# A change to a kernel

A Trainium2 kernel in raw Bass. Each change is traced through the code before it is run; then its result is given, and at the end why.

## The inputs

From the reference program:

~~~python
kernel_name = 'mk_adaln_d1_jaxref_r8_40161d'
_drawn_inputs = setup_inputs
def setup_inputs(seed: int=0):
    np.random.seed(seed)
    _w = jnp.asarray
    def _L0_attn_setup():
        import jax, jax.numpy as jnp
        import numpy as np
        B, L, E, H = (4, 128, 128, 16)
        D = E // H
        SPARSITY = 0.4
        NEG_INF = jnp.float32(-1e+30)
        key = jax.random.key(seed)
        ks = jax.random.split(key, 8)
        s = 0.02
        return {'hidden_states': jax.random.normal(ks[0], (B, L, E), jnp.float32), 'qkv_w': jax.random.normal(ks[1], (3 * E, E), jnp.float32) * s, 'qkv_b': jax.random.normal(ks[2], (3 * E,), jnp.float32) * s, 'r_w1': jax.random.normal(ks[3], (E // 4, E), jnp.float32) * s, 'r_b1': jax.random.normal(ks[4], (E // 4,), jnp.float32) * s, 'r_w2': jax.random.normal(ks[5], (H, E // 4), jnp.float32) * s, 'r_b2': jax.random.normal(ks[6], (H,), jnp.float32) * s}
    _L0_attn_in = _L0_attn_setup()
    def _L0_ffn_setup():
        import jax, jax.numpy as jnp
        import numpy as np
        B, T, D, E = (4, 128, 128, 8)
        HD = 4 * D
        key = jax.random.key(seed)
        k1, k2, k3, k4 = jax.random.split(key, 4)
        std = 0.5 * D ** (-0.5)
        bound = 3.0 ** 0.5 * std
        x = jax.random.normal(k1, (B, T, D), dtype=jnp.float32)
        router_w = jax.random.normal(k2, (E, D), dtype=jnp.float32) * 0.02
        expert_fc = jax.random.uniform(k3, (E, D, HD), dtype=jnp.float32, minval=-bound, maxval=bound)
        expert_proj = jax.random.normal(k4, (E, D, HD), dtype=jnp.float32) * 0.02
        return {'x': x, 'router_w': router_w, 'expert_fc': expert_fc, 'expert_proj': expert_proj}
    _L0_ffn_in = _L0_ffn_setup()
    _L0_c = _w((lambda *s: np.random.randn(*s).astype(np.float32) * 0.05)(1, 128))
    _L0_wmod = _w((lambda *s: np.random.randn(*s).astype(np.float32) * 0.05)(128, 6 * 128) * 128 ** (-0.5))
    _d = {'L0_attn_hidden_states': _L0_attn_in['hidden_states'], 'L0_attn_qkv_w': _L0_attn_in['qkv_w'], 'L0_attn_qkv_b': _L0_attn_in['qkv_b'], 'L0_attn_r_w1': _L0_attn_in['r_w1'], 'L0_attn_r_b1': _L0_attn_in['r_b1'], 'L0_attn_r_w2': _L0_attn_in['r_w2'], 'L0_attn_r_b2': _L0_attn_in['r_b2'], 'L0_ffn_router_w': _L0_ffn_in['router_w'], 'L0_ffn_expert_fc': _L0_ffn_in['expert_fc'], 'L0_ffn_expert_proj': _L0_ffn_in['expert_proj'], 'L0_c': _L0_c, 'L0_wmod': _L0_wmod}
    _x0 = _d['L0_attn_hidden_states']
    _d['L0_attn_hidden_states'] = jax.random.normal(jax.random.fold_in(jax.random.key(seed), 1), (1, 2048, 128), dtype=_x0.dtype)
    del _x0
    return _d
def setup_inputs(seed=0):
    import zlib
    import numpy as np
    out = dict(_drawn_inputs(seed))
    spreads = {}
    factors = {'L0_attn_qkv_w': 8.0,
     'L0_attn_qkv_b': 8.0,
     'L0_attn_r_w1': 8.0,
     'L0_attn_r_b1': 8.0,
     'L0_attn_r_w2': 8.0}
    for name, (base, spread) in spreads.items():
        noise = np.random.default_rng([zlib.crc32(name.encode()), seed]).standard_normal(out[name].shape)
        drawn = base * np.exp(spread * noise) if base else spread * noise
        out[name] = jnp.asarray(drawn.astype(out[name].dtype))
    for name, factor in factors.items():
        out[name] = (out[name] * factor).astype(out[name].dtype)
    return out
~~~

## The kernel

This version passes the check below. Parts that the changes do not touch are left out, as marked.

~~~python
import itertools
from contextlib import ExitStack
import concourse.bass as bass
from concourse import mybir
P = 128
F32 = mybir.dt.float32
BF16 = mybir.dt.bfloat16
FP16 = mybir.dt.float16
I32 = mybir.dt.int32
U32 = mybir.dt.uint32
ALU = mybir.AluOpType
ACT = mybir.ActivationFunctionType
AX = mybir.AxisListType
L = 2048
E = 128
H = 16
D = E // H
KEEP = int(L * 0.4)
NT = L // P
NP = H // 2
# ... lines 21 to 24 left out
BLOCKS = 7
STEPS = 13
# ... lines 27 to 29 left out
PARTS = 3
KROWS = 6 * D
SROWS = KROWS + PARTS
KTCOLS = 7 * P
HALF = P // 2
CODES = 2 * BLOCKS
NQ = 4
CHUNK = L // NQ
NCH = NP * NQ
UPC = 16
# ... lines 40 to 46 stand in the diff
    order = [(0, qt, f, 0) for qt in range(4) for f in range(2)]
    order += [(1, qt, f, 0) for qt in range(2) for f in range(2)]
    order += [(0, qt, f, 1) for qt in range(4) for f in range(2)]
    order += [(1, qt, f, 1) for qt in range(2) for f in range(2)]
    order += [(1, qt, f, e) for qt in range(2, 4) for f in range(2) for e in (1, 0)]
    return order + [(n, qt, f, e) for n in range(2, NCH) for qt in range(4) for f in range(2) for e in (1, 0)]
ORDER = unit_order()
NU = len(ORDER)
LAST = [max(u for u in range(NU) if ORDER[u][0] == n) for n in range(NCH)]
def ring_table():
    ring = [("unit", u) for u in range(LEAD)]
    for n in range(NCH):
        for j in range(UPC):
            if j == TURN_AFTER and n % NQ == 1 and n // NQ + 1 < NP:
                ring.append(("turn", n // NQ + 1))
            if LEAD + UPC * n + j < NU:
                ring.append(("unit", LEAD + UPC * n + j))
    return ring
RING_USE = ring_table()
RING_AT = {use: pos for pos, use in enumerate(RING_USE)}
NE = 8
HD = 4 * E
SLOT_TILES = NT + NE
ROUNDS = 11
CHUNKS = 8
CT = L // CHUNKS
def constants():
    import numpy as np
    p = np.arange(P)
    cols = {}
    cols["ident"] = np.eye(P)
    cols["same_head"] = (p[:, None] % H == p[None, :] % H)
    cols["before"] = (p[:, None] % H == p[None, :] % H) & (p[:, None] // H < p[None, :] // H)
# ... lines 80 to 87 stand in the diff
        add[:, i, 7:] = 2 * i + 1
        add[:, i, 6] = np.where(p < REM, 2 * i, np.where(p >= GAP, 2 * i + 1, 1 << 20))
    cols["row_add"] = add.reshape(P, -1)
    cols["shift"] = (np.where(p % H % 2 == 0, 0, GAP) - 1.0 - NOT_KEPT)[:, None]
    holds = ((p < REM) | (p >= GAP))
    cols["holds"] = holds[:, None]
    cols["sum_groups"] = (p[:, None] % 32 == np.arange(32)[None, :])
    cols["number"] = P * np.arange(NT)[None, :] + p[:, None]
    cols["lower"] = (p[:, None] < p[None, :])
    cols["expert"] = np.broadcast_to(np.repeat(np.arange(NE), NT) - NE, (P, NE * NT))
    cols["slot_tile"] = np.broadcast_to(np.repeat(np.arange(SLOT_TILES), NE), (P, SLOT_TILES * NE))
    st = np.zeros((ROUNDS + 1, 4))
    for r in range(ROUNDS):
        st[r] = np.arange(4) * (2.0 ** -4) * 4.0 ** -r
    cols["steps"] = np.broadcast_to(st.reshape(1, -1), (P, 4 * (ROUNDS + 1)))
    at, n = {}, 0
    for k, v in cols.items():
        at[k] = (n, n + v.shape[1])
        n += v.shape[1]
    table = np.concatenate([np.asarray(v, np.float32) for v in cols.values()], axis=1)
    return np.ascontiguousarray(table), at
def build(nc, x, w_q, w_kv, b_q, b_kv, w_r1, b_r1, w_r2, b_r2, c_col, wmod, w_route, w_fc, w_proj, const, out):
    _, at = constants()
# ... lines 111 to 114 left out
    with ExitStack() as ctx:
        def sb(name, shape, dt=F32):
            return ctx.enter_context(nc.sbuf_tensor(name, shape, dt))
        def ps(name, shape, dt=F32):
            return ctx.enter_context(nc.psum_tensor(name, shape, dt))
        def sem(name):
            return ctx.enter_context(nc.semaphore(name))
# ... lines 122 to 151 left out
        QP = sb("QP", [P, PARTS, L], BF16)
        WE = sb("WE", [P, NE, 2 * HD])
# ... lines 154 to 165 left out
        need = sb("need", [P, 2])
        lo_of = sb("lo_of", [P, H, NT], FP16)
        key_of = sb("key_of", [P, H, NT], FP16)
# ... lines 169 to 175 stand in the diff
        KR = sb("KR", [P, 2, 2, STEPS, D])
        KS = sb("KS", [P, 2, STEPS, 64], BF16)
        RS = sb("RS", [P, 2, P], BF16)
        VS = sb("VS", [P, 2, STEPS, 32])
# ... lines 180 to 183 left out
        tile_max = sb("tile_max", [P, 2, UPC])
        NM = sb("NM", [P, 2, PARTS, 4])
        NMB = NM[:, :, :, :].rearrange("p e a t -> p (e a t)").bitcast(BF16)
        MT = sb("MT", [2 * PARTS * 4, 2, P], BF16)
        PR = sb("PR", [P, KSTEPS, 1024])
        flat = PR[:, :, :].rearrange("p k c -> p (k c)")
# ... lines 190 to 205 left out
        zeros = sb("zeros", [P, E + 1])
# ... lines 207 to 231 left out
        WFC, WPROJ = WB[:, :, 0:HD], WB[:, :, HD:]
        ST = ps("ST", [P, 2, 1024])
        SC = ps("SC", [P, RING, 512])
        OP = ps("OP", [P, 512])
        MP, MI = SC[:, 1, :], SC[:, 2, :]
        def bank(pos):
# ... lines 238 to 243 stand in the diff
            if n == NCH - 1:
                return SC[:, 0, 0:P]
            return ST[:, (KSTEPS * (n + 1) + 3) % 2, 640:640 + P]
        def cc(name):
            a, b = at[name]
            return C[:, a:b]
        ident, same_head, before = cc("ident"), cc("same_head"), cc("before")
        token, row_add, steps = cc("token"), cc("row_add"), cc("steps")
        const_in = sem("const_in")
        w_in = sem("w_in")
        bias_in = sem("bias_in")
        kv_ready = sem("kv_ready")
# ... lines 256 to 267 stand in the diff
        scattered = sem("scattered")
        slots_in = sem("slots_in")
        added = sem("added")
        slots_zero = sem("slots_zero")
        wr2_zero = sem("wr2_zero")
        pool_step = sem("pool_step")
# ... lines 274 to 281 stand in the diff
        prep_ready = sem("prep_ready")
# ... lines 283 to 289 stand in the diff
        slot_ready = sem("slot_ready")
        owner_ready = sem("owner_ready")
        y_ready = sem("y_ready")
# ... lines 293 to 300 left out
        h1_done = sem("h1_done")
        h1_ready = sem("h1_ready")
        logit_done = sem("logit_done")
# ... lines 304 to 309 stand in the diff
        kt_ready = sem("kt_ready")
        otr_done = sem("otr_done")
        o_copied = sem("o_copied")
# ... lines 313 to 330 left out
        search_dve = sem("search_dve")
        search_pe = sem("search_pe")
        sel_pe = sem("sel_pe")
# ... lines 334 to 342 stand in the diff
        kt_even = sem("kt_even")
        s_filled = sem("s_filled")
# ... lines 345 to 361 left out
        kv_t = kv_dram.rearrange("(t p h) d -> p t (h d)", p=P, h=H)
        @block.sync
        def _(sp):
            for g in range(4):
                sp.dma_start(X[:, 4 * g:4 * g + 4, :], x_t[:, 4 * g:4 * g + 4, :]).then_inc(x_in[g], 16)
                if g == 1:
                    sp.dma_start(C[:, :], const).then_inc(const_in, 16)
            for dst, src in ((WR1, w_r1), (WR2S, w_r2), (BR1, b_r1), (BR2, b_r2), (WQ, w_q), (WKV, w_kv), (BQ, b_q),
                             (WROUTE, w_route)):
                sp.dma_start(dst[:, :], src).then_inc(w_in, 16)
            sp.dma_start(BG[:, :, :, :], b_kv).then_inc(bias_in, 16)
            for g in range(4):
                sp.wait_ge(kv_ready, 2 * g + 2)
                sp.dma_start(kv_t[:, 4 * g:4 * g + 4, :], KV[:, 4 * g:4 * g + 4, :]).then_inc(kv_out, 16)
# ... lines 376 to 386 stand in the diff
                    for row, k in ((0, 3), (3, 2), (5, 1)):
                        sp.dma_start(QS[64 * e + D * row:64 * e + D * (row + k), i % 2, :],
                                     src[0:D * k, :]).then_inc([qs_even, qs_odd][i % 2], 16)
            def m_rows(n):
                c = n % NQ
                sp.wait_ge(mt_ready, n + 1)
                for e in range(2):
                    dst = QS[64 * e + KROWS:64 * e + SROWS, n // NQ % 2, CHUNK * c:CHUNK * (c + 1)]
                    sp.dma_start(dst.rearrange("a (t q) -> a t q", q=P), MT[12 * e:12 * e + 12, n % 2, :])\
                        .then_inc(mrow, 16)
# ... lines 397 to 402 stand in the diff
                    load_q(n // NQ + 1)
                if n + 1 < NCH:
                    m_rows(n + 1)
            sp.wait_ge(x2_ready, 2 + 3)
            sp.dma_start(out_t, X2).then_inc(out_in, 16)
            sp.wait_ge(scattered, 16 * NT)
            sp.dma_start(HS[:, :, :], slots_dram.rearrange("(t p) e -> p t e", p=P)).then_inc(slots_in, 16)
            sp.wait_ge(added, 16 * SLOT_TILES)
            sp.wait_ge(slots_zero, 16)
        @block.gpsimd
        def _(pool):
            next_step = itertools.count(1).__next__
            nc.gpsimd.memset(WR2[:, :, :], 0.0).then_inc(wr2_zero, 1)
            nc.gpsimd.memset(zeros[:, 0:E], 0.0).then_inc(wr2_zero, 1)
            nc.gpsimd.memset(zeros[:, E:E + 1], float(1 << 20)).then_inc(wr2_zero, 1)
            nc.gpsimd.memset(KS[:, :, :, :], 0.0).then_inc(pool_step, 1)
            nc.gpsimd.memset(VS[:, :, :, :], 0.0).then_inc(pool_step, 1)
# ... lines 420 to 434 left out
            for b in range(2):
                nc.gpsimd.memset(KS[:, b, 0:12, KROWS:SROWS], 1.0).then_inc(pool_step, 1)
                pool.wait_ge(pool_step, next_step())
                nc.gpsimd.tensor_copy(KS[:, b, 12, KROWS:SROWS], holds.to_broadcast([P, PARTS])).then_inc(pool_step, 1)
                pool.wait_ge(pool_step, next_step())
                nc.gpsimd.memset(VS[:, b, 0:12:2, D:D + 1], 1.0).then_inc(pool_step, 1)
                pool.wait_ge(pool_step, next_step())
                nc.gpsimd.memset(VS[:, b, 1:12:2, 16 + D:16 + D + 1], 1.0).then_inc(pool_step, 1)
                pool.wait_ge(pool_step, next_step())
                nc.gpsimd.tensor_copy(VS[0:64, b, 12, D:D + 1], holds[0:64, :]).then_inc(pool_step, 1)
                pool.wait_ge(pool_step, next_step())
                nc.gpsimd.tensor_copy(VS[64:128, b, 12, 16 + D:16 + D + 1], holds[64:128, :]).then_inc(pool_step, 1)
                pool.wait_ge(pool_step, next_step())
            nc.gpsimd.tensor_copy(place16[:, :, :], cc("place").rearrange("p (q a) -> p q a", a=1)
                                  .to_broadcast([P, HALF, NT])).then_inc(place_ready, 1)
# ... lines 450 to 453 left out
            def gathers(i, tiles=range(STEPS), fetched=gathered):
                pool.wait_ge(idx_ready, i + 1)
                if i >= 2:
                    pool.wait_ge(v_ready, i)
                    pool.wait_ge(o_norm, 2 * (i - 2))
                for s in tiles:
                    pool.indirect_dma_start(
                        G[:, i % 2, slot_of(s), :], None, kv_dram,
                        bass.IndirectOffsetOnAxis(ap=idx[:, i, s:s + 1].bitcast(U32), axis=0),
                        bounds_check=L * H - 1, oob_is_err=False).then_inc(fetched, 16)
            def prep(i):
                b = i % 2
                pool.wait_ge(gathered, 16 * (STEPS * i))
# ... lines 467 to 490 left out
            def prep_v(i):
# ... lines 492 to 495 left out
                if i >= 2:
                    pool.wait_ge(pv_done, 4 * NQ * (i - 1))
                nc.gpsimd.tensor_copy(VS[:, b, 0:12:2, 0:D], G[:, b, 0:12:2, D:2 * D]).then_inc(v_step, 1)
                pool.wait_ge(v_step, 3 * i + 1)
                nc.gpsimd.tensor_copy(VS[:, b, 1:12:2, 16:16 + D], G[:, b, 1:12:2, D:2 * D]).then_inc(v_step, 1)
                pool.wait_ge(v_step, 3 * i + 2)
                nc.gpsimd.tensor_copy(VS[0:64, b, 12, 0:D], G[0:64, b, 12, D:2 * D]).then_inc(v_step, 1)
# ... lines 503 to 505 left out
            def weighted(i):
                pool.wait_ge(rec_ready, i + 1)
                pool.wait_ge(v_ready, min(i + 3, NP))
                for e in range(2):
                    nc.gpsimd.tensor_tensor(AT[:, :, 2 * D * i + D * e:2 * D * i + D * (e + 1)],
                                            OTS[:, i % 2, :, 16 * e:16 * e + D],
                                            REC[:, i % 2, :, e:e + 1].to_broadcast([P, NT, D]), ALU.mult)\
                        .then_inc(o_norm, 1)
# ... lines 514 to 529 left out
            pool.wait_ge(o_norm, 2 * (NP - 1))
# ... lines 531 to 548 left out
        def _(act):
# ... lines 550 to 563 left out
            for g in range(4):
                act.wait_ge(xt_done, g + 1)
                nc.scalar.activation(HT[:, 512 * g:512 * g + 512], ST[:, g // 2, 512 * (g % 2):512 * (g % 2) + 512],
# ... lines 567 to 570 left out
            nc.scalar.activation(H1[:, :], SC[:, 0, :], ACT.Relu, bias=BR1[:, 0:1]).then_inc(h1_ready, 1)
            act.wait_ge(logit_done, 1)
            nc.scalar.activation(logit_sigmoid[:, :], SC[:, 1, 0:CT], ACT.Sigmoid, bias=BR2[:, 0:1]).then_inc(score0, 1)
            act.wait_ge(score0, 1)
            nc.scalar.activation(raw_score[:, :], logit_sigmoid[:, :], ACT.Sigmoid).then_inc(score0, 1)
            for n in range(NT // 2):
                act.wait_ge(kv_done, n + 1)
                nc.scalar.activation(KV[:, 2 * n:2 * n + 2, :].rearrange("p t c -> p (t c)"),
                                     [OP[:, :], MI][n % 2], ACT.Copy).then_inc(kv_ready, 1)
            act.wait_ge(warm, 1)
            nc.scalar.activation(warmed[:, 0:1], ccol[:, :], ACT.Exp).then_inc(warm, 1)
            for part in range(PARTS):
                for g in range(4):
                    act.wait_ge(q_done, 4 * part + g + 1)
# ... lines 585 to 590 stand in the diff
            def copy_mt(n):
                act.wait_ge(mtr_done, n + 1)
                if n >= 2:
                    act.wait_ge(mrow, 32 * (n - 1))
                nc.scalar.activation(MT[:, n % 2, :], turned_m(n), ACT.Copy).then_inc(mt_ready, 1)
            def copy_kt(i):
                act.wait_ge(ktr_done, i)
                nc.scalar.activation(KT[:, i % 2, :], bank16(RING_AT["turn", i])[:, 0:KTCOLS], ACT.Copy)\
                    .then_inc(kt_ready, 1)
            def copy_o(n):
                act.wait_ge(pv_done, 4 * (n + 1))
                if n >= 1:
                    act.wait_ge(otr_done, n)
                nc.scalar.activation(OS[:, :], OP[:, :], ACT.Copy).then_inc(o_copied, 1)
            def copy_ot(n):
                i, c = n // NQ, n % NQ
                act.wait_ge(otr_done, n + 1)
                if i >= 2:
                    act.wait_ge(o_norm, 2 * (i - 1))
                nc.scalar.activation(OTS[:, i % 2, 4 * c:4 * c + 4, :].rearrange("p t c -> p (t c)"), turned_o(n),
                                     ACT.Copy).then_inc(ot_ready, 1)
            def weights(n, k, weighed):
                act.wait_ge(st_filled, KSTEPS * n + k + 1)
                if n >= 1:
                    act.wait_ge(pv_done, 4 * (n - 1) + weighed)
                cols = 512 if k == 3 else 1024
                nc.scalar.activation(PR[:, k, 0:cols], ST[:, (KSTEPS * n + k) % 2, 0:cols], ACT.Exp,
                                     scale=float(D) ** -0.5).then_inc(exp_done, 1)
            copy_mt(0)
            for n in range(NCH):
# ... lines 621 to 628 left out
                if n >= 1:
                    act.wait_ge(otr_done, n)
# ... lines 631 to 653 left out
            for q in range((SLOT_TILES + 3) // 4):
                n = min(4, SLOT_TILES - 4 * q)
                act.wait_ge(hst_done, q + 1)
                nc.scalar.activation(HT[:, 512 * q:512 * q + P * n], ST[:, q % 2, 0:P * n],
                                     ACT.Identity, bias=mod_col[:, 3:4], scale=one_cb[:, 0:1])\
                    .then_inc(hst_ready, 1)
            def squared_relu(n, b):
# ... lines 661 to 663 left out
                nc.scalar.activation(RL[:, b, :], SC[:, b, :], ACT.Relu).then_inc(relu_done, 1)
# ... lines 665 to 672 left out
        def _(dve):
            v = nc.vector
            next_step = itertools.count(1).__next__
            v.memset(ones[:, :], 1.0).then_inc(dve_step, 1)
# ... lines 677 to 682 stand in the diff
                dve.wait_ge(x_in[g], 16)
                for t in range(4 * g, 4 * g + 4):
# ... lines 685 to 688 left out
            def normalize1(g):
# ... lines 690 to 692 left out
                for t in range(4 * g, 4 * g + 4):
                    v.tensor_scalar(XN[:, t, :], X[:, t, :], mv[:, t, 0:1], rstd[:, t:t + 1], ALU.subtract,
                                    ALU.mult).then_inc(xn_ready, 1)
# ... lines 696 to 698 left out
            v.tensor_tensor(silu[:, :], ccol[:, :], csig[:, :], ALU.mult).then_inc(dve_step, 1)
            dve.wait_ge(dve_step, next_step())
            v.tensor_scalar(silu_b[:, :], ones[:, :], silu[:, 0:1], None, ALU.mult).then_inc(silu_ready, 1)
# ... lines 702 to 707 left out
            v.tensor_copy(mod_col[:, :], OP[:, 0:6]).then_inc(mod_ready, 1)
# ... lines 709 to 715 left out
            v.tensor_scalar(gsign[:, :, :].rearrange(g2), g_ps, 0.0, 2.0, ALU.is_ge, ALU.mult).then_inc(dve_step, 1)
            dve.wait_ge(dve_step, next_step())
            v.tensor_scalar(gneg[:, :, :].rearrange(g2), g_ps, -1.0, 0.25, ALU.mult, ALU.max).then_inc(dve_step, 1)
# ... lines 719 to 731 left out
            v.tensor_copy(lowerb[:, :], cc("lower")).then_inc(dve_step, 1)
# ... lines 733 to 735 left out
            v.tensor_scalar(minusb[:, :], ident, -1.0, None, ALU.mult).then_inc(init_dve, 1)
# ... lines 737 to 742 left out
            for r in range(ROUNDS):
# ... lines 744 to 754 left out
                v.scalar_tensor_tensor(candidate[:, r + 1, :], reached[:, r:r + 1].to_broadcast([P, 4]),
                                       2.0 ** -4 * 4.0 ** -r, next_from[:, r, :], ALU.mult, ALU.add).then_inc(dve_step, 1)
                dve.wait_ge(dve_step, next_step())
            T = candidate[:, ROUNDS, 0:1]
# ... lines 759 to 772 left out
            v.tensor_scalar(need[:, 0:1], offsets[:, 2:3], -1.0, float(KEEP), ALU.mult, ALU.add).then_inc(dve_step, 1)
# ... lines 774 to 776 left out
            v.scalar_tensor_tensor(W1[:, :], SE[:, :], need[:, 1:2], ties[:, :], ALU.is_le, ALU.mult)\
# ... lines 778 to 785 left out
            v.scalar_tensor_tensor(W1[:, :], W4[:, :], cc("shift"), W2[:, :], ALU.add, ALU.mult)\
# ... lines 787 to 792 left out
            v.tensor_single_scalar(lo_int[:, :], place_int[:, :], HALF - 1, ALU.bitwise_and).then_inc(dve_step, 1)
            dve.wait_ge(dve_step, next_step())
            v.tensor_single_scalar(key_int[:, :], place_int[:, :], 6, ALU.logical_shift_right).then_inc(dve_step, 1)
            dve.wait_ge(dve_step, next_step())
            v.tensor_copy(lo_of[:, :, :].rearrange("p h t -> p t h"), lo_int[:, :].rearrange("p (t h) -> p t h", h=H))\
# ... lines 798 to 820 stand in the diff
                for e in range(2):
                    h = 2 * i + e
                    v.tensor_tensor(A1[:, i % 2, e, :, :], place16[:, :, :],
# ... lines 824 to 842 stand in the diff
                def rep(ap, n):
                    return ap.rearrange("p s (a d) -> p s a d", a=1).to_broadcast([P, count, n, D])
                def stack(c, n):
                    return KS[:, 0, tiles, D * c:D * (c + n)].rearrange("p s (a d) -> p s a d", a=n)
                k, k1, k2 = G[:, 0, tiles, 0:D], KR[:, 0, 0, tiles, :], KR[:, 0, 1, tiles, :]
                v.tensor_tensor(G[:, 0, tiles, :], G[:, 0, tiles, :], BG[:, 0, tiles, :], ALU.add).then_inc(k_first, 1)
                dve.wait_ge(k_first, first + 1)
                v.tensor_copy(stack(0, 3), rep(k, 3)).then_inc(k_first, 1)
                dve.wait_ge(k_first, first + 2)
                v.tensor_tensor(k1, k, KS[:, 0, tiles, 0:D], ALU.subtract).then_inc(k_first, 1)
                dve.wait_ge(k_first, first + 3)
                v.tensor_copy(stack(3, 2), rep(k1, 2)).then_inc(k_first, 1)
                dve.wait_ge(k_first, first + 4)
                v.tensor_tensor(k2, k1, KS[:, 0, tiles, 3 * D:4 * D], ALU.subtract).then_inc(k_first, 1)
                dve.wait_ge(k_first, first + 5)
# ... lines 858 to 860 left out
            prep(slice(0, 13, 2), EARLY, gathered_early, 0, k_first)
# ... lines 862 to 865 left out
            v.tensor_copy(KT[0:64, 0, :], SC[0:64, 1, :].bitcast(BF16)[:, 0:KTCOLS]).then_inc(kt_even, 1)
# ... lines 867 to 870 left out
                v.tensor_reduce(tile_max[:, n % 2, at_col:at_col + 1], bank(RING_AT["unit", u])[:, 0:410 - f], AX.X,
                                ALU.max).then_inc(s_reduced, 1)
            def split_max(n, step):
                part = NMB.rearrange("p (e a t w) -> p e a t w", e=2, a=PARTS, w=2)[:, :, :, :, 1]
# ... lines 875 to 880 left out
                elif step == 1:
                    dve.wait_ge(m_chain, 2 * n + 1)
                    v.tensor_tensor(NM[:, :, 1, :], NM[:, :, 0, :], part[:, :, 0, :], ALU.subtract).then_inc(m_chain, 1)
                else:
                    dve.wait_ge(m_chain, 2 * n + 2)
                    v.tensor_tensor(NM[:, :, 2, :], NM[:, :, 1, :], part[:, :, 1, :], ALU.subtract).then_inc(m_split, 1)
            def reciprocal(i):
                dve.wait_ge(ot_ready, NQ * (i + 1))
                if i >= 2:
                    dve.wait_ge(o_norm, 2 * (i - 1))
                v.reciprocal(REC[:, i % 2, :, :], OTS[:, i % 2, :, D::16]).then_inc(rec_ready, 1)
            def units(first, last):
# ... lines 893 to 900 left out
            for n in range(NCH):
                first = LEAD + UPC * n
# ... lines 903 to 914 left out
            v.tensor_copy(XN2[:, :, E:E + 1], cc("number").rearrange("p (t a) -> p t a", a=1)).then_inc(tail_step, 1)
            dve.wait_ge(tail_step, next_tail())
            def last_pair(g):
                ts = slice(4 * g, 4 * g + 4)
                dve.wait_ge(ot_ready, NCH - NQ + g + 1)
                v.reciprocal(REC[:, 1, ts, :], OTS[:, 1, ts, D::16]).then_inc(tail_step, 1)
                dve.wait_ge(tail_step, next_tail())
                for e in range(2):
                    c0 = E - 2 * D + D * e
                    v.tensor_tensor(AT[:, ts, c0:c0 + D], OTS[:, 1, ts, 16 * e:16 * e + D],
                                    REC[:, 1, ts, e:e + 1].to_broadcast([P, 4, D]), ALU.mult).then_inc(tail_step, 1)
                    last = next_tail()
                dve.wait_ge(tail_step, last)
                v.tensor_tensor(GAT[:, ts, last_heads], AT[:, ts, last_heads],
                                gate[:, 0:1, last_heads].to_broadcast([P, 4, 2 * D]), ALU.mult).then_inc(tail_step, 1)
# ... lines 930 to 939 left out
            def normalize2(g):
# ... lines 941 to 943 left out
                for t in range(4 * g, 4 * g + 4):
                    v.tensor_scalar(XN2[:, t, 0:E], X2[:, t, :], mv[:, t, 0:1], rstd[:, t:t + 1], ALU.subtract,
                                    ALU.mult).then_inc(xn2_ready, 1)
# ... lines 947 to 965 left out
            v.tensor_tensor(te(LE[:, 2, :]), te(LE[:, 1, :]), bc(LM[:, 2, :]), ALU.mult).then_inc(tail_step, 1)
# ... lines 967 to 969 left out
            v.tensor_tensor(te(LE[:, 3, :]), te(LE[:, 2, :]), bc(LM[:, 3, :]), ALU.is_equal).then_inc(tail_step, 1)
            dve.wait_ge(tail_step, next_tail())
            expert = cc("expert").rearrange("p (e t) -> p t e", e=NE)
            v.tensor_tensor(te(LE[:, 4, :]), te(LE[:, 3, :]), expert, ALU.mult).then_inc(tail_step, 1)
# ... lines 974 to 982 left out
            v.tensor_copy(TOT[:, :, :].rearrange("p e t -> p (e t)"), OP[:, P:2 * P]).then_inc(tail_step, 1)
            dve.wait_ge(tail_step, next_tail())
            v.tensor_tensor_scan(CUM[:, 1:], ones[:, 0:NE * NT], TOT[:, :, :].rearrange("p e t -> p (e t)"), 0.0,
                                 ALU.mult, ALU.add).then_inc(tail_step, 1)
# ... lines 987 to 1014 left out
            v.tensor_tensor(SLB[:, :, :], SLC[:, :, :], OH[:, :, :], ALU.mult).then_inc(tail_step, 1)
# ... lines 1016 to 1020 left out
            v.tensor_tensor(TE[:, :, :], cc("slot_tile").rearrange("p (s e) -> p s e", e=NE),
                            EN[:, 3:4, :].to_broadcast([P, SLOT_TILES, NE]), ALU.is_ge).then_inc(tail_step, 1)
# ... lines 1023 to 1027 left out
            dve.wait_ge(we_in, 32)
# ... lines 1029 to 1043 left out
            def gated_result(n, b):
                dve.wait_ge(down_done, n + 1)
                v.tensor_tensor(YS[:, bass.ds(n, 1), :].rearrange("p a e -> p (a e)"), ST[:, b, 0:E], gate[:, 1, :],
                                ALU.mult).then_inc(y_ready, 1)
# ... lines 1048 to 1063 left out
        def _(pe):
            mm = nc.tensor.matmul
# ... lines 1066 to 1086 left out
            mm(SC[:, 1, 0:CT], WR2[:, 1, :], H1[:, CT:2 * CT], start=False, stop=True).then_inc(logit_done, 1)
# ... lines 1088 to 1099 left out
            def q_rest(part, g):
                pe.wait_ge(q_ready, 4 * (part - 1) + g + 1)
                mm(ST[:, g // 2, 512 * (g % 2):512 * (g % 2) + 512], minusb[:, :], QP[:, part - 1, 512 * g:512 * g + 512],
                   start=False, stop=True, skip_group_check=True).then_inc(q_done, 1)
            pe.wait_ge(score0, 2)
            pe.wait_ge(init_dve, 2)
            for r in range(ROUNDS):
                pe.wait_ge(search_dve, 3 * (r + 1))
                mm(SC[:, r % 2, 0:3], same_head16[:, :], counts[:, r, :], start=True, stop=True).then_inc(search_pe, 1)
# ... lines 1109 to 1113 left out
            mm(MP[:, 0:2], before, totals[:, :], start=True, stop=True)
            mm(MP[:, 2:4], same_head, totals[:, :], start=True, stop=True).then_inc(pos_done, 1)
# ... lines 1116 to 1119 left out
            for u in range(2):
                last = nc.tensor.transpose(MP[:, P * u:P * u + P], W5[:, P * u:P * u + P], ident)
            last.then_inc(pos_done, 1)
# ... lines 1123 to 1142 stand in the diff
                    pe.wait_ge(idx_ready, NP)
                    pe.wait_ge(kt_even, 1)
                    return bank(pos)
                kind, number = RING_USE[pos - RING]
                if kind == "turn":
                    pe.wait_ge(kt_ready, number)
                else:
                    pe.wait_ge(s_reduced, number + 1)
                return bank(pos)
            def score_unit(u):
                n, qt, f, e = ORDER[u]
                i, c = n // NQ, n % NQ
                if c == 0 and i >= 1 and ORDER[u - 1][0] == n - 1:
                    pe.wait_ge([qs_even, qs_odd][i % 2], 96 * (i // 2 + 1))
                    pe.wait_ge(kt_ready, i)
                to = ring(("unit", u))
                rows = slice(64 * e, 64 * e + KROWS)
                q = QS[rows, i % 2, CHUNK * c + P * qt:CHUNK * c + P * (qt + 1)]
                if f == 0:
                    last = mm(to[:, 0:410], q, KT[rows, i % 2, 0:410], start=True, stop=True)
                elif e == 0:
                    last = mm(to[:, 0:409], q, KT[rows, i % 2, 410:KEEP], start=True, stop=True)
                else:
                    mm(to[:, 0:358], q, KT[rows, i % 2, 410:768], start=True, stop=True)
                    last = mm(to[:, 358:409], q, KT[rows, i % 2, 768 + GAP:KTCOLS], start=True, stop=True)
                last.then_inc(s_filled, 1)
# ... lines 1169 to 1173 left out
                    nc.tensor.transpose(to[:, P * k:P * k + P], KS[:, i % 2, 2 * k:2 * k + 2, :].rearrange("p s c -> p (s c)"),
                                        identb[:, :])
                nc.tensor.transpose(to[:, 6 * P:7 * P], RS[:, i % 2, :], identb[:, :]).then_inc(ktr_done, 1)
# ... lines 1177 to 1192 stand in the diff
                        pe.wait_ge(ot_ready, n)
                    if k == 5 and n + 1 < NCH:
                        pe.wait_ge(mt_ready, n + 2)
                    if n == 0 and k == 1:
                        pe.wait_ge(mt_ready, 1)
                rows = slice(0, 64 + SROWS) if k == 3 else slice(64 * e, 64 * e + SROWS)
# ... lines 1199 to 1207 stand in the diff
                    pe.wait_ge(v_ready, i + 1)
                    if n >= 1:
                        pe.wait_ge(o_copied, n)
# ... lines 1211 to 1219 stand in the diff
                for g in range(4):
                    last = mm(OP[32 * g:32 * g + 32, P * g:P * g + P], VS[:, i % 2, 12, :], PR[:, 3, P * g:P * g + P],
                              start=False, stop=False, skip_group_check=True)
                last.then_inc(pv_done, 1)
            pe.wait_ge(prepared0, 1)
            for k in range(6):
                nc.tensor.transpose(SC[0:64, 1, :].bitcast(BF16)[:, P * k:P * k + P], KS[:, 0, 2 * k, :], identb[:, :])
            nc.tensor.transpose(SC[0:64, 1, :].bitcast(BF16)[:, 6 * P:7 * P], RS[:, 0, 0:64], identb[:, :])\
# ... lines 1228 to 1230 left out
            for u in range(12):
                score_unit(u)
            pe.wait_ge(prepared0, 2)
            for k in range(6):
                nc.tensor.transpose(OP[64:128, :].bitcast(BF16)[:, P * k:P * k + P], KS[:, 0, 2 * k + 1, :], identb[:, :])
            nc.tensor.transpose(OP[64:128, :].bitcast(BF16)[:, 6 * P:7 * P], RS[:, 0, 64:128], identb[:, :])\
                .then_inc(ktr_odd, 1)
            pe.wait_ge(kt_odd, 1)
            for u in range(12, LAST[0] + 5):
                score_unit(u)
            pe.wait_ge(q_ready, 4 * PARTS)
# ... lines 1242 to 1279 stand in the diff
                    last = mm(OP[:, NE * t:NE * t + NE], H2T[:, P * t:P * t + P], WROUTE[:, :], start=True, stop=True)
                last.then_inc(route_done, 1)
            for g in range(4):
                for t in range(4 * g, 4 * g + 4):
                    pe.wait_ge(xn2_ready, t + 1)
                    c0 = 512 * (g % 2) + P * (t % 4)
                    last = nc.tensor.transpose(ST[:, g // 2, c0:c0 + P], XN2[:, t, 0:E], ident)
# ... lines 1287 to 1291 left out
            mm(OP[:, 0:P], lowerb[:, :], OHB[:, :], start=True, stop=True)
            mm(OP[:, P:2 * P], onesb[:, :], OHB[:, :], start=True, stop=True).then_inc(rank_done, 1)
# ... lines 1294 to 1336 left out
def kernel(**inputs):
# ... lines 1338 to 1344 left out
    arrays = {
# ... lines 1346 to 1351 left out
        "b_r1": np.tile(g["L0_attn_r_b1"], 4).reshape(P, 1),
        "w_r2": np.tile(g["L0_attn_r_w2"].T, (4, 1)),
        "b_r2": np.tile(g["L0_attn_r_b2"], CHUNKS).reshape(P, 1),
# ... lines 1355 to 1369 left out
~~~

## The check

Each version is built for the chip and then run in the instruction-level simulator with its race detector on. The run must end, and the outputs must be finite and agree with the reference within bounds. A version can fail by a data race, a semaphore race, a deadlock, NaN or inf, wrong values, a read of memory that it has not written, or a refusal by the build. The simulator fills memory that was never written with NaN and refuses most reads of bytes that still belong to an earlier tile.

## Change 1, to the kernel above

~~~diff
--- before.py
+++ after.py
@@ -40,7 +40,7 @@
 LEAD = 28
 KSTEPS = 7
 RING = 3
-TURN_AFTER = 8
+TURN_AFTER = 7
 def slot_of(s):
     return 2 * s if s < SHARED else 12 if s == SHARED else 2 * (s - SHARED - 1) + 1
 def unit_order():
@@ -80,8 +80,12 @@
     cols["place"] = np.broadcast_to(np.arange(HALF), (P, HALF))
     u, js = np.arange(NT) // CHUNKS, np.arange(NT) % CHUNKS
     cols["token"] = (CT * js + P * u)[None, :] + p[:, None]
-    code = np.concatenate([2 * np.arange(BLOCKS) + hi for hi in range(2)])
-    cols["code"] = np.broadcast_to(code, (P, CODES))
+    cols["code"] = np.broadcast_to(np.arange(CODES), (P, CODES))
+    to_row = np.zeros((P, 2, STEPS))
+    for e in range(2):
+        for c in range(CODES):
+            to_row[32 * e + c, c % 2, 6 * e + c // 2] = 1
+    cols["to_row"] = to_row.reshape(P, -1)
     add = np.zeros((P, NP, STEPS))
     for i in range(NP):
         add[:, i, :6] = 2 * i
@@ -169,7 +173,9 @@
         place16 = sb("place16", [P, HALF, NT], FP16)
         ABUF = sb("ABUF", [P, 2112])
         A1 = ABUF[:, 0:2048].bitcast(FP16).rearrange("p (b e q t) -> p b e q t", b=2, e=2, q=HALF)
-        B0 = sb("B0", [P, 2, NT, CODES], FP16)
+        B0 = WE.rearrange("p n c -> p (n c)")[:, 0:H * NT * CODES // 2].bitcast(FP16)\
+            .rearrange("p (h t c) -> p h t c", h=H, t=NT)
+        by_code = sb("by_code", [64, 2, HALF])
         B1 = sb("B1", [P, H, NT, CODES], FP16)
         idx = sb("idx", [P, NP, STEPS], I32)
         G = sb("G", [P, 2, STEPS, 2 * D])
@@ -238,6 +244,8 @@
             return SC[:, pos % RING, :]
         def bank16(pos):
             return SC[:, pos % RING, :].bitcast(BF16)
+        def tokens_of(i):
+            return SC[:, [0, 2][i % 2], 0:HALF], [OP[:, 0:STEPS], ST[:, 0, 0:STEPS]][i % 2]
         def turned_m(n):
             return ST[0:2 * PARTS * 4, (KSTEPS * (n - 1) + 3) % 2, 512:576].bitcast(BF16)
         def turned_o(n):
@@ -256,12 +264,13 @@
         kv_out = sem("kv_out")
         q_ready = sem("q_ready")
         qparts_out = sem("qparts_out")
-        we_in = sem("we_in")
         qs_zero = sem("qs_zero")
         qs_even = sem("qs_even")
         qs_odd = sem("qs_odd")
         mt_ready = sem("mt_ready")
         mrow = sem("mrow")
+        idx_ready = sem("idx_ready")
+        we_in = sem("we_in")
         st_filled = sem("st_filled")
         x2_ready = sem("x2_ready")
         out_in = sem("out_in")
@@ -274,8 +283,8 @@
         wr2_in = sem("wr2_in")
         place_ready = sem("place_ready")
         init_pool = sem("init_pool")
-        idx_ready = sem("idx_ready")
         v_ready = sem("v_ready")
+        o_norm = sem("o_norm")
         gathered = sem("gathered")
         k_step = sem("k_step")
         ktr_done = sem("ktr_done")
@@ -283,7 +292,6 @@
         pv_done = sem("pv_done")
         v_step = sem("v_step")
         rec_ready = sem("rec_ready")
-        o_norm = sem("o_norm")
         prepared0 = sem("prepared0")
         gate_ready = sem("gate_ready")
         gated = sem("gated")
@@ -304,6 +312,9 @@
         score0 = sem("score0")
         kv_done = sem("kv_done")
         q_done = sem("q_done")
+        idx_mm = sem("idx_mm")
+        row_mm = sem("row_mm")
+        code_copied = sem("code_copied")
         ktr_odd = sem("ktr_odd")
         kt_odd = sem("kt_odd")
         mtr_done = sem("mtr_done")
@@ -334,9 +345,8 @@
         pos_done = sem("pos_done")
         pos_ready = sem("pos_ready")
         places_ready = sem("places_ready")
-        codes_step = sem("codes_step")
-        codes_ready = sem("codes_ready")
-        idx_mm = sem("idx_mm")
+        column_step = sem("column_step")
+        columns_ready = sem("columns_ready")
         onehot_ready = sem("onehot_ready")
         k_first = sem("k_first")
         ktr_even = sem("ktr_even")
@@ -376,11 +386,8 @@
             for part in range(PARTS):
                 sp.wait_ge(q_ready, 4 * part + 4)
                 sp.dma_start(q_parts_dram[:, part, :, :], QP[:, part, :]).then_inc(qparts_out, 16)
-            for n, w_part in enumerate((w_fc, w_proj)):
-                sp.dma_start(WE[:, :, HD * n:HD * (n + 1)], w_part.rearrange("n p c -> p n c"))\
-                    .then_inc(we_in, 16)
             sp.wait_ge(qparts_out, 16 * PARTS)
-            sp.wait_ge(qs_zero, 2)
+            sp.wait_ge(qs_zero, 3)
             def load_q(i):
                 for e in range(2):
                     src = q_parts_dram[2 * i + e:2 * i + e + 1, :, :, :].rearrange("h a d l -> (h a d) l")
@@ -397,6 +404,10 @@
             load_q(0)
             load_q(1)
             m_rows(0)
+            sp.wait_ge(idx_ready, NP)
+            for n, w_part in enumerate((w_fc, w_proj)):
+                sp.dma_start(WE[:, :, HD * n:HD * (n + 1)], w_part.rearrange("n p c -> p n c"))\
+                    .then_inc(we_in, 16)
             for n in range(NCH):
                 if n % NQ == 0 and 1 <= n // NQ < NP - 1:
                     sp.wait_ge(st_filled, KSTEPS * n)
@@ -585,6 +596,15 @@
                     nc.scalar.activation(QP[:, part, 512 * g:512 * g + 512],
                                          ST[:, g // 2, 512 * (g % 2):512 * (g % 2) + 512],
                                          ACT.Identity, bias=BQ[:, 0:1]).then_inc(q_ready, 1)
+            act.wait_ge(qs_zero, 1)
+            for i in range(NP):
+                act.wait_ge(idx_mm, i + 1)
+                if i >= 2:
+                    act.wait_ge(row_mm, i - 1)
+                for e in range(2):
+                    rows = slice(32 * e, 32 * e + CODES)
+                    nc.scalar.activation(by_code[rows, i % 2, :], tokens_of(i)[0][rows, :], ACT.Copy)\
+                        .then_inc(code_copied, 1)
             act.wait_ge(ktr_odd, 1)
             nc.scalar.activation(KT[64:128, 0, :], OP[:, :].bitcast(BF16)[64:128, 0:KTCOLS], ACT.Copy)\
                 .then_inc(kt_odd, 1)
@@ -677,6 +697,7 @@
             dve.wait_ge(dve_step, next_step())
             v.memset(eps[:, :], EPS).then_inc(dve_step, 1)
             dve.wait_ge(dve_step, next_step())
+            v.memset(by_code[:, :, :], 0.0).then_inc(qs_zero, 1)
             for r in (32, 96):
                 v.memset(QS[r:r + 32, :, :].bitcast(F32), 0.0).then_inc(qs_zero, 1)
             def statistics(g):
@@ -798,23 +819,16 @@
                 .then_inc(places_ready, 1)
             v.tensor_copy(key_of[:, :, :].rearrange("p h t -> p t h"), key_int[:, :].rearrange("p (t h) -> p t h", h=H))\
                 .then_inc(places_ready, 1)
-            code = cc("code")
-            def codes_first():
-                v.tensor_tensor(B0[:, :, :, :], key_of[:, 0:2, :].rearrange("p h (t a) -> p h t a", a=1)
-                                .to_broadcast([P, 2, NT, CODES]),
-                                code.rearrange("p (h t c) -> p h t c", h=1, t=1).to_broadcast([P, 2, NT, CODES]),
-                                ALU.is_equal).then_inc(codes_step, 1)
-                dve.wait_ge(codes_step, 1)
-                v.tensor_tensor(B1[:, 0:2, :, :], B0[:, :, :, :],
-                                token.rearrange("p (h t c) -> p h t c", h=1, c=1).to_broadcast([P, 2, NT, CODES]),
-                                ALU.mult).then_inc(codes_ready, 1)
-            def codes_rest():
-                for col in range(CODES):
-                    number = 2 * (col % BLOCKS) + col // BLOCKS
-                    last = v.scalar_tensor_tensor(B1[:, 2:H, :, col], key_of[:, 2:H, :], float(number),
-                                                  token.rearrange("p (h t) -> p h t", h=1).to_broadcast([P, H - 2, NT]),
-                                                  ALU.is_equal, ALU.mult)
-                last.then_inc(codes_ready, 1)
+            def columns(h0, h1, step):
+                n = h1 - h0
+                v.tensor_tensor(B0[:, h0:h1, :, :], key_of[:, h0:h1, :].rearrange("p h (t a) -> p h t a", a=1)
+                                .to_broadcast([P, n, NT, CODES]),
+                                cc("code").rearrange("p (h t c) -> p h t c", h=1, t=1).to_broadcast([P, n, NT, CODES]),
+                                ALU.is_equal).then_inc(column_step, 1)
+                dve.wait_ge(column_step, step)
+                v.tensor_tensor(B1[:, h0:h1, :, :], B0[:, h0:h1, :, :],
+                                token.rearrange("p (h t c) -> p h t c", h=1, c=1).to_broadcast([P, n, NT, CODES]),
+                                ALU.mult).then_inc(columns_ready, 1)
             def onehot(i):
                 if i >= 2:
                     dve.wait_ge(idx_mm, i - 1)
@@ -824,19 +838,20 @@
                                     lo_of[:, h:h + 1, :].to_broadcast([P, HALF, NT]), ALU.is_equal)\
                         .then_inc(onehot_ready, 1)
             def index(i):
-                dve.wait_ge(idx_mm, i + 1)
-                v.scalar_tensor_tensor(idx[:, i, :], SC[:, [0, 2][i % 2], 0:STEPS], float(H),
+                dve.wait_ge(row_mm, i + 1)
+                v.scalar_tensor_tensor(idx[:, i, :], tokens_of(i)[1], float(H),
                                        row_add[:, STEPS * i:STEPS * (i + 1)], ALU.mult, ALU.add).then_inc(idx_ready, 1)
             dve.wait_ge(places_ready, 2)
             dve.wait_ge(place_ready, 1)
-            codes_first()
+            columns(0, 2, 1)
             onehot(0)
-            codes_rest()
+            columns(2, 4, 2)
+            onehot(1)
             index(0)
-            for i in range(1, NP):
+            columns(4, H, 3)
+            for i in range(2, NP):
                 onehot(i)
-                if i >= 2:
-                    index(i - 1)
+                index(i - 1)
             index(NP - 1)
             def prep(tiles, count, landed, first, done):
                 dve.wait_ge(landed, 16 * count)
@@ -1123,20 +1138,29 @@
             for g in range(4):
                 q_rest(2, g)
             def index_mm(i):
-                pe.wait_ge(codes_ready, 2 if i else 1)
+                pe.wait_ge(columns_ready, min(i + 1, 3))
                 pe.wait_ge(onehot_ready, 2 * i + 2)
                 if i >= 2:
-                    pe.wait_ge(idx_ready, i - 1)
+                    pe.wait_ge(code_copied, 2 * (i - 1))
                 for e in range(2):
                     for t in range(NT):
-                        for hi in range(2):
-                            last = mm(SC[HALF * hi:HALF * (hi + 1), [0, 2][i % 2], 6 * e:6 * e + BLOCKS],
-                                      A1[:, i % 2, e, :, t], B1[:, 2 * i + e, t, BLOCKS * hi:BLOCKS * (hi + 1)],
-                                      start=(e == 0 and t == 0), stop=(e == 1 and t == NT - 1), skip_group_check=True)
+                        last = mm(tokens_of(i)[0][32 * e:32 * e + CODES, :], B1[:, 2 * i + e, t, :], A1[:, i % 2, e, :, t],
+                                  start=(t == 0), stop=(t == NT - 1), skip_group_check=True)
                 last.then_inc(idx_mm, 1)
+            def row_to_partition(i):
+                pe.wait_ge(code_copied, 2 * i + 2)
+                if i >= 2:
+                    pe.wait_ge(idx_ready, i - 1)
+                to_row = cc("to_row").rearrange("p (w s) -> p w s", w=2)
+                for hi in range(2):
+                    last = mm(tokens_of(i)[1][HALF * hi:HALF * (hi + 1), :], by_code[:, i % 2, :], to_row[0:64, hi, :],
+                              start=True, stop=True)
+                last.then_inc(row_mm, 1)
             pe.wait_ge(kv_ready, NT // 2)
+            pe.wait_ge(q_ready, 4 * PARTS)
             for i in range(NP):
                 index_mm(i)
+                row_to_partition(i)
             def ring(use):
                 pos = RING_AT[use]
                 if pos < RING:
@@ -1177,16 +1201,17 @@
             def turn_m(n):
                 pe.wait_ge(m_split, n + 1)
                 nc.tensor.transpose(turned_m(n), NMB[:, 1::2], identb[:, :]).then_inc(mtr_done, 1)
-            def turn_o(n):
+            def turn_o(n, tiles):
                 pe.wait_ge(o_copied, n + 1)
-                for t in range(4):
+                for t in tiles:
                     last = mm(turned_o(n)[:, 32 * t:32 * t + 32], OS[:, P * t:P * t + P], cc("sum_groups"),
                               start=True, stop=True)
-                last.then_inc(otr_done, 1)
-            def scores(n, k, e):
+                if tiles[-1] == 3:
+                    last.then_inc(otr_done, 1)
+            def scores(n, k, e, first):
                 i, c = n // NQ, n % NQ
                 at_step = KSTEPS * n + k
-                if e == 0:
+                if first:
                     if at_step >= 2:
                         pe.wait_ge(exp_done, at_step - 1)
                     if k == 5 and n >= 1:
@@ -1199,9 +1224,9 @@
                 tile = 6 if k == 3 else k - (k > 3)
                 last = mm(ST[:, at_step % 2, 512 * e:512 * e + 512], KT[rows, i % 2, P * tile:P * tile + P],
                           QS[rows, i % 2, CHUNK * c:CHUNK * (c + 1)], start=True, stop=True)
-                if e == 1 or k == 3:
+                if not first or k == 3:
                     last.then_inc(st_filled, 1)
-            def weigh(n, steps_, first=False):
+            def weigh(n, steps_, part, first=False):
                 i = n // NQ
                 pe.wait_ge(exp_done, KSTEPS * n + max(steps_) + 1)
                 if first:
@@ -1211,9 +1236,11 @@
                 for g in range(4):
                     k, e = steps_[g // 2], g % 2
                     tile = 2 * (k - (k > 3)) + e
-                    last = mm(OP[32 * g:32 * g + 32, :], VS[:, i % 2, tile, :], PR[:, k, 512 * e:512 * e + 512],
-                              start=first, stop=False, skip_group_check=True)
-                last.then_inc(pv_done, 1)
+                    last = mm(OP[32 * g:32 * g + 32, 256 * part:256 * part + 256], VS[:, i % 2, tile, :],
+                              PR[:, k, 512 * e + 256 * part:512 * e + 256 * part + 256],
+                              start=first and part == 0, stop=False, skip_group_check=True)
+                if part == 1:
+                    last.then_inc(pv_done, 1)
             def weigh_shared(n):
                 i = n // NQ
                 pe.wait_ge(exp_done, KSTEPS * n + 4)
@@ -1242,38 +1269,50 @@
             turn_m(0)
             for u in range(LAST[0] + 5, LEAD):
                 score_unit(u)
-            pe.wait_ge(mrow, 32)
             for n in range(NCH):
-                units = iter([u for u in range(LEAD + UPC * n, LEAD + UPC * n + UPC) if u < NU])
+                units = [u for u in range(LEAD + UPC * n, LEAD + UPC * n + UPC) if u < NU]
                 def unit():
-                    u = next(units, None)
-                    if u is not None:
-                        score_unit(u)
+                    if units:
+                        score_unit(units.pop(0))
                 pe.wait_ge(mrow, 32 * (n + 1))
                 for k in range(KSTEPS):
-                    scores(n, k, 0)
-                    unit()
+                    e = 1 - ORDER[units[0]][3] if units else 0
                     if k == 3:
+                        scores(n, k, 0, True)
+                        unit()
+                        if n >= 1:
+                            turn_o(n - 1, (0, 1))
+                        unit()
+                        if n >= 1:
+                            turn_o(n - 1, (2, 3))
                         if n + 1 < NCH:
                             turn_m(n + 1)
-                        if n >= 1:
-                            turn_o(n - 1)
-                    else:
-                        scores(n, k, 1)
+                        continue
+                    scores(n, k, e, True)
+                    unit()
+                    scores(n, k, 1 - e, False)
                     unit()
                     if k == 1:
-                        if n >= 1:
-                            weigh(n - 1, (5, 6))
-                        unit()
-                        unit()
+                        for part in range(2):
+                            if n >= 1:
+                                weigh(n - 1, (5, 6), part)
+                            if part == 0:
+                                unit()
                     if k == 2 and n % NQ == 1 and n // NQ + 1 < NP:
                         turn_k(n // NQ + 1)
                     if k == 4:
-                        weigh(n, (0, 1), first=True)
-                weigh_shared(n)
-                weigh(n, (2, 4))
-            weigh(NCH - 1, (5, 6))
-            turn_o(NCH - 1)
+                        weigh(n, (0, 1), 0, first=True)
+                        unit()
+                        weigh(n, (0, 1), 1, first=True)
+                    if k == 5:
+                        weigh_shared(n)
+                weigh(n, (2, 4), 0)
+                unit()
+                weigh(n, (2, 4), 1)
+                assert not units
+            for part in range(2):
+                weigh(NCH - 1, (5, 6), part)
+            turn_o(NCH - 1, (0, 1, 2, 3))
             def route(g):
                 pe.wait_ge(h2_ready, g + 1)
                 for t in range(4 * g, 4 * g + 4):
~~~

### Trace

1. Hunks in order.
- `TURN_AFTER` 8 → 7: ring positions of the K turns.
- Constants: `code` in natural order; new `to_row`, 26 columns of `C`.
- `B0` becomes a view of `WE`; new `by_code` [64,2,64] fp32.
- `tokens_of(i)`: SC bank 0 or 2 columns 0:64, and OP or ST bank 0 columns 0:13.
- Semaphores: `codes_*` removed; `row_mm`, `code_copied`, `column_step`, `columns_ready` added; others moved.
- Sync: `WE` loads moved after `idx_ready` NP; `qs_zero` wait 2 → 3.
- Scalar: copies of token rows into `by_code`. Vector: its memset, `columns`, new order of `onehot`/`index`.
- Tensor: `index_mm` swaps operands, new `row_to_partition`, an early wait for `q_ready`.
- Main loop: `turn_o`, `scores`, `weigh` split or reordered; unit placement changed.

2. Space. `B0` loses 2·16·14·2 = 896 bytes per partition; `by_code` adds 512 and `to_row` 104. Use falls. The view takes 16·16·14/2 = 1792 fp32 words of the 8192 in `WE`; `WE` is created before `B0`. Semaphores grow by two net.

3. Values. Is the same index produced? The old columns were `BLOCKS * hi + b`, number 2b+hi, written to partition 64·hi+q, column 6e+b. Now by_code[32e+c, q] holds the token, and `to_row[32 * e + c, c % 2, 6 * e + c // 2] = 1` sends code c to half c%2, column 6e+c//2. For e=0, c=13 that is half 1, column 6; for e=1, c=0 it is half 0, column 6. Column 6 sums both heads, as the old overlapping `6 * e:6 * e + BLOCKS` did. Tokens reach 2047, exact in fp16. The second product is fp32 against 0/1. Values agree.

4. Unwritten rows. `row_to_partition` reads all 64 partitions of `by_code`, while Scalar writes only 0–13 and 32–45. The rest come from `v.memset(by_code[:, :, :], 0.0).then_inc(qs_zero, 1)`. This is Vector's first increment of `qs_zero`, and Vector is a strict FIFO, so `act.wait_ge(qs_zero, 1)` is met by it alone. Scalar's `code_copied` carries the order on to Tensor. The QS zeroing needs two more increments, hence `sp.wait_ge(qs_zero, 3)`.

5. Operands. `index_mm`: stationary B1 [128,14] fp16, moving A1 [128,64] fp16, output partitions 0–13 or 32–45, both legal column starts. `row_to_partition`: both operands fp32 on partitions 0–63, outputs at partition 0 or 64, 13 columns. Scalar reads PSUM and writes SBUF. In `index` only one tensor input is in PSUM. All are legal.

6. Index pipeline.
- i=0: `columns_ready` 1 (heads 0,1), `onehot_ready` 2, then `idx_mm` 1, two copies, `code_copied` 2, `row_mm` 1, `index(0)`.
- i=1 uses `columns_ready` 2 (heads 2,3).
- i=2 needs `columns_ready` 3, `onehot_ready` 6 and `code_copied` 2, so SC bank 0 has been read. The row product waits `idx_ready` 1, so OP has been read. Scalar waits `row_mm` 1 before refilling `by_code[:, 0]`.
- i=7: `code_copied` 12, `idx_ready` 6, `row_mm` 6; each names i=5.

Could Vector block this? `index(0)` comes before `columns(4, H, 3)` but needs only `row_mm` 1, which Tensor issues before `index_mm(1)`. `onehot(i)` waits `idx_mm` i-1, which frees its A1 buffer. No cycle.

7. First use of these banks. OP carried KV results and ST the Q parts. `pe.wait_ge(kv_ready, NT // 2)` and the new `pe.wait_ge(q_ready, 4 * PARTS)` cover Scalar's reads. Scalar reaches the twelve Q copies before its new loop, and `q_rest(2, g)` precedes the wait on Tensor. Search reads of SC 0 precede `columns_ready` on Vector. Afterwards, the first ring uses wait `idx_ready` NP, so OP, ST and SC banks 0 and 2 are free before units and K turns write them. Consecutive i use different banks, so Scalar and Vector reads do not meet Tensor writes.

8. `WE` reuse. Can a weight load overwrite live `B0`? `sp.wait_ge(idx_ready, NP)` needs `index(7)`, hence `row_mm` 8, hence `columns_ready` 3, which is the product that reads `B0`. The reader completed. Within `columns`, `column_step` 1, 2, 3 match the calls. The later reader keeps `dve.wait_ge(we_in, 32)`. Sync's place after `m_rows(0)` holds up nothing the indices need.

9. Ring positions. Units per chunk: k=0 gives 2, k=1 gives 3, k=2 gives 2, so 7 precede `turn_k`, equal to the new constant. Then k=3 gives 2 (9), k=4 three (12), k=5 two (14), k=6 two (16). The trailing `unit()` finds an empty list, and `assert not units` holds. Chunk 30 has units 508–511, chunk 31 none; `if units else 0` guards the lookup. The third use after a turn still falls in k=4, where it waits `kt_ready` as before.

10. `scores` with either head first. The waits are now under `if first:`, and `st_filled` increments on the second matmul or at k=3: seven per chunk. For n=0, e=1 may first write ST slot 0 columns 512 up, where `turned_m(0)` lay. The removed `mrow` 32 wait is repeated by `pe.wait_ge(mrow, 32 * (n + 1))`; `m_rows(0)` itself waited `mt_ready` 1. Closed.

11. `weigh` halves. Part 0 with `start` clears written-bits for the whole bank in quadrant g and fills columns 0:256. The Trainium skill's PSUM page says a matmul without the flag overwrites where the bit is clear, so part 1 fills 256:512 properly. Only a unit on SC intervenes. `weigh_shared` runs at k=5, after both halves. `pv_done` still rises (0,1), shared, (2,4), (5,6), each on the final matmul, and matmuls complete in order. Scalar's PR reuse counts keep their meaning.

12. `turn_o` now precedes `turn_m`, both in the second bank of slot (7n+3)%2. Could Scalar read one while Tensor writes the other? Scalar's order sits partly in left-out lines. The printed `act.wait_ge(otr_done, n)` is redundant before `copy_ot`, so it suggests `copy_mt` follows, whose `mtr_done` wait covers the new order. That stays inference. `turn_o` waits `o_copied` n, needing `pv_done` 4n, issued at k=1. `turn_m` needs units through 16n+34; 16n+36 have been issued. At k=5 `ot_ready` and `mt_ready` guard the bank's next writer.

13. No fault was found. The riskiest new access is `B0` inside `WE`, closed by `sp.wait_ge(idx_ready, NP)`. The remaining doubt is Scalar's unseen order in step 12, which could give a bank conflict or a cycle. The forecast is a pass.

Verdict before the run: it passes the check (chance of passing: 82 in 100).

### Result

The version passed the check. It also gave the right result on a Trainium2 chip.

## Why change 1 passed

A near version failed with a data race:

~~~text
PsumBankConflict: PSUM bank conflict (core 0): PE WRITE(OP) and the earlier PE WRITE(OP) both use PSUM bank 7, partitions 0-31, and nothing orders them: the earlier instruction is PE instruction #106 and engine PE is only synchronized with PE instructions through #105. PSUM collision: two Tensor Engine matmuls from different row tiles (stationary operands at SBUF partitions 0 and 32, tiling mode 32x64) write the same PSUM bank quadrant (partitions 0-63 and 0-63) without ordering. The PE array runs different row tiles of one tiling mode concurrently; on trn2 this is NRT error 1004 (PSUM_COLLISION) at 4 or more fp32 columns per matmul and silently wrong sums at 1-2 columns.
[cut]
~~~

From that version to this one:

~~~diff
--- before.py
+++ after.py
@@ -388,5 +388,5 @@
                 sp.dma_start(q_parts_dram[:, part, :, :], QP[:, part, :]).then_inc(qparts_out, 16)
             sp.wait_ge(qparts_out, 16 * PARTS)
-            sp.wait_ge(qs_zero, 2)
+            sp.wait_ge(qs_zero, 3)
             def load_q(i):
                 for e in range(2):
@@ -597,4 +597,5 @@
                                          ST[:, g // 2, 512 * (g % 2):512 * (g % 2) + 512],
                                          ACT.Identity, bias=BQ[:, 0:1]).then_inc(q_ready, 1)
+            act.wait_ge(qs_zero, 1)
             for i in range(NP):
                 act.wait_ge(idx_mm, i + 1)
@@ -697,4 +698,5 @@
             v.memset(eps[:, :], EPS).then_inc(dve_step, 1)
             dve.wait_ge(dve_step, next_step())
+            v.memset(by_code[:, :, :], 0.0).then_inc(qs_zero, 1)
             for r in (32, 96):
                 v.memset(QS[r:r + 32, :, :].bitcast(F32), 0.0).then_inc(qs_zero, 1)
@@ -1151,9 +1153,7 @@
                     pe.wait_ge(idx_ready, i - 1)
                 to_row = cc("to_row").rearrange("p (w s) -> p w s", w=2)
-                for e in range(2):
-                    rows = slice(32 * e, 32 * e + CODES)
-                    for hi in range(2):
-                        last = mm(tokens_of(i)[1][HALF * hi:HALF * (hi + 1), :], by_code[rows, i % 2, :],
-                                  to_row[rows, hi, :], start=(e == 0), stop=(e == 1), skip_group_check=True)
+                for hi in range(2):
+                    last = mm(tokens_of(i)[1][HALF * hi:HALF * (hi + 1), :], by_code[:, i % 2, :], to_row[0:64, hi, :],
+                              start=True, stop=True)
                 last.then_inc(row_mm, 1)
             pe.wait_ge(kv_ready, NT // 2)
~~~

The weakest place is the new `row_to_partition`, which adds two heads' code rows into one PSUM region. The near version did this with two matmuls per half, on `rows = slice(32 * e, 32 * e + CODES)`, using `start=(e == 0), stop=(e == 1)`. Their stationary operands began at SBUF partitions 0 and 32, so they were different row tiles. The message says so: "stationary operands at SBUF partitions 0 and 32, tiling mode 32x64", both writing partitions 0-63 of OP. The pair is likely e=0 and e=1 with hi=0, for an even i.

The deciding rule comes from the message and the Trainium skill's PSUM page: two row tiles of one tiling mode may not write one bank and quadrant at the same time, and queue order on the Tensor engine does not separate them.

The passing version contracts all 64 partitions in one matmul per half: `by_code[:, i % 2, :], to_row[0:64, hi, :]` with `start=True, stop=True`. Both halves start at partition 0, and their outputs lie in different quadrants. The sum over heads now happens inside the array.

That reads rows no copy fills, so `v.memset(by_code[:, :, :], 0.0).then_inc(qs_zero, 1)` zeroes them, `act.wait_ge(qs_zero, 1)` orders the copies after it, and the sync wait rises to 3.

The trace in hindsight. The forecast was right. Steps 4 and 5 come nearest: they note that rows outside 0–13 and 32–45 are zeroed and that both row products read partitions 0–63. The trace never asked whether two row tiles could meet in OP or ST, which is the danger the near version met; the merged matmul closes it without being credited. Step 12 rested on Scalar's left-out order and said so; the pass settles that doubt for the simulator, and the chip run gave the right result.

To carry over. When small matmuls on different SBUF start partitions accumulate into the same PSUM bank and quadrant, check whether they are different row tiles of one tiling mode, since Tensor queue order does not separate those. If they are merged into one contraction, check that the rows in between are written.
